# A change to a kernel

A Trainium2 kernel in raw Bass. Each change is traced through the code before it is run; then its result is given, and at the end why.

## The inputs

From the reference program:

~~~python
kernel_name = 'mk_audio_tower_d1_tok_audfeat1024_r4_d98b23'
~~~

The reference program's inputs, by name, type and shape:

~~~text
x: float32 [32, 750, 256]
L0_attn_Wq: float32 [256, 256]
L0_attn_Wk: float32 [256, 256]
L0_attn_Wv: float32 [256, 256]
L0_attn_Wb: float32 [256, 4]
L0_attn_conv_q_w: float32 [256, 4]
L0_attn_conv_k_w: float32 [256, 4]
L0_attn_conv_v_w: float32 [256, 4]
L0_attn_fir_short_w: float32 [4, 64, 3]
L0_attn_fir_long_w: float32 [4, 64, 63]
L0_attn_mlp_w1: float32 [288, 512]
L0_attn_mlp_b1: float32 [512]
L0_attn_mlp_w2: float32 [512, 16]
L0_attn_mlp_b2: float32 [16]
L0_attn_gate_log_temp: float32 [4]
L0_attn_o_norm_w: float32 [64]
L0_attn_Wo: float32 [256, 256]
L0_ffn_proj_w: float32 [6, 256]
L0_ffn_anchors: float32 [6, 6]
L0_ffn_routing_temp: float32 []
L0_ffn_w1: float32 [6, 256, 128]
L0_ffn_w2: float32 [6, 128, 256]
~~~

## The kernel

This version passes the check below. Parts that the changes do not touch are left out, as marked.

~~~python
from contextlib import ExitStack
import concourse.bass as bass
from concourse import mybir
F32 = mybir.dt.float32
ALU = mybir.AluOpType
ACT = mybir.ActivationFunctionType
AX = mybir.AxisListType
P = 128
D = 256
HALF = D // P
SEG, STEP = 256, 2
BLK = 3
T = BLK * P
NH, DH = 4, 64
NM = BLK * NH
CK, FS, FL = 4, 3, 63
MC = 2 * D // P
# ... lines 18 to 20 left out
NE, DE, ND = 6, 128, 6
SC = 32
NQ = P // SC
QT, KBT, KT, KTOK, VTOK = (n * HALF * T for n in range(5))
# ... lines 25 to 29 left out
class Signal:
    def __init__(self, sem, per, primed=1):
        self.sem, self.per, self.primed = sem, per, primed
    def now(self, it, k=None):
        return self.sem, (it + self.primed) * self.per + (self.per if k is None else k)
    def before(self, it, back=1):
        return self.sem, (it + (self.primed - back + 1)) * self.per
def even_heads_first(blk, h):
    return (h % 2) * (NM // 2) + blk * (NH // 2) + h // 2
def audio_tower(nc, x, w, out):
    NB = x.shape[0]
    NSYS = NB * NM * NQ // P
    with ExitStack() as ctx:
        def sem(name):
            return ctx.enter_context(nc.semaphore(name))
        def banks():
            return [c.enter_context(nc.psum_tensor(f"bank{n}", [P, 512], F32)) for n in range(8)]
        signals = []
        def signal(name, per=1, primed=1):
            signals.append(Signal(sem(name), per, primed))
            return signals[-1]
# ... lines 51 to 59 left out
        bank = banks()
        def sb(name, shape):
            return ctx.enter_context(nc.sbuf_tensor(name, shape, F32))
        ident = sb("ident", [P, P])
        upper = sb("upper", [P, 2 * P])
        expanded = ctx.enter_context(nc.semaphore("expanded"))
# ... lines 66 to 93 left out
def first_phase(nc, x, w, shared, v_all):
    NB, dram, bank, ident, upper, expanded = (shared[k] for k in ("NB", "dram", "bank", "ident", "upper", "expanded"))
    with ExitStack() as c:
        def sb(name, shape):
            return c.enter_context(nc.sbuf_tensor(name, shape, F32))
        signals = []
        def signal(name, per=1, primed=1):
            signals.append(Signal(c.enter_context(nc.semaphore(name)), per, primed))
            return signals[-1]
        loaded = c.enter_context(nc.semaphore("p1_weights"))
# ... lines 104 to 236 left out
        with nc.Block() as block:
# ... lines 238 to 294 left out
            def _(pe):
                def transpose_x(n, s, pair):
                    pe.wait_ge(*x_loaded[s].now(pair))
                    pe.wait_ge(*xnT0_copied.before(n))
                    pe.wait_ge(*xnT1_copied.before(n))
# ... lines 300 to 305 left out
                def scores(n):
                    pe.wait_ge(*xT01_copied.now(n))
                    pe.wait_ge(*xT2_copied.now(n))
                    pe.wait_ge(*h_ready.before(n))
# ... lines 310 to 344 left out
                def head_values(it, s):
                    pe.wait_ge(*sq_ready.now(it))
                    pe.wait_ge(*at_copied.before(it))
# ... lines 348 to 438 left out
            def _(act):
                def copy(dst, src):
                    return act.activation(dst, src, ACT.Copy)
                def copy_xT(n):
                    act.wait_ge(*xT_ready.now(n, 1))
                    copy(xT[:, 0:2, :, :].rearrange("p b a t -> p (b a t)"), bank[0][:, :]).then_inc(xT01_copied.sem, 1)
                def exp_scores(n):
                    act.wait_ge(*negmax_ready.now(n))
                    for b in range(BLK):
                        act.activation(E[:, b, :], bank[2][:, b * P:(b + 1) * P], ACT.Exp, bias=negmax[:, b:b + 1],
                                       scale=float(D) ** -0.5, accum_out=rs[:, b:b + 1]).then_inc(probs_ready.sem, 1)
                def copy_probsT(n):
                    act.wait_ge(*probsT_ready.now(n))
                    copy(PT[:, :, :].rearrange("p b t -> p (b t)"), bank[1][:, 0:T]).then_inc(probsT_copied.sem, 1)
                def divide_attn(n, s, pair):
# ... lines 454 to 456 left out
                    act.wait_ge(*h_stored[s].before(pair))
                    for b in range(BLK):
                        act.activation(H[:, b, :], attn_bank[b // 2][:, (b % 2) * D:(b % 2 + 1) * D], ACT.Copy,
                                       scale=rinv[:, b:b + 1]).then_inc(h_ready.sem, 1)
                def copy_xnT(n, s):
                    act.wait_ge(*xnT_ready.now(n, 1))
                    copy(chans(pb[s], XNT)[:, 0, :], bank[1][:, 0:T]).then_inc(xnT0_copied.sem, 1)
                def exp_beta(n):
                    act.wait_ge(*hvk_ready.now(n))
                    act.wait_ge(*beta_step.before(n))
                    act.activation(eb[:, :].rearrange("p (b h) -> p b h", b=BLK),
                                   hvk[:, :, 2 * NH:],
                                   ACT.Exp, scale=-1.0).then_inc(eb_ready.sem, 1)
# ... lines 470 to 473 left out
                def silu(it, s, j):
                    dst = (chans(pa[s], QT), chans(pa[s], KT), VT)[j // 2]
                    act.wait_ge(*conv_step.now(it, 6 * (j // 2) + 5 + j % 2))
                    if j == 4:
                        act.wait_ge(*fir_step.before(it))
                        act.wait_ge(*vtok_ready.before(it))
                    act.activation(dst[:, j % 2, :], Y[:, j, :], ACT.Silu).then_inc(silu_done.sem, 1)
                def body(a=None, b=None, c=None, s=0, apair=None, bpair=None):
                    if a is not None:
                        copy_xT(a)
                    if c is not None:
                        act.wait_ge(*hv_ready.now(c))
                        copy(HVT[:, :], bank[6][0:HV, 0:T]).then_inc(hv_copied.sem, 1)
# ... lines 487 to 489 left out
                    if c is not None:
# ... lines 491 to 493 left out
                        copy(field(pa[s], KTOK)[:, 2 * D:], bank[7][:, 0:D]).then_inc(ktok_copied.sem, 1)
# ... lines 495 to 503 left out
                    if c is not None:
                        act.wait_ge(*kbT_ready.now(c, 1))
                        copy(chans(pa[s], KBT)[:, 0, :], bank[6][:, 0:T]).then_inc(kbT0_copied.sem, 1)
# ... lines 507 to 510 left out
                    if c is not None:
                        act.wait_ge(*fs_ready.now(c))
                        act.wait_ge(*fs_stored.before(c))
                        copy(fsk[:, 0:2 * D], bank[6][:, :])
                        copy(fsk[:, 2 * D:], bank[7][:, 0:D]).then_inc(fs_copied.sem, 1)
                    if b is not None:
                        act.wait_ge(*pack_stored[1 - s].before(bpair))
# ... lines 518 to 520 left out
                        act.wait_ge(*ssq_ready.before(b))
# ... lines 522 to 537 left out
            def _(dve):
# ... lines 539 to 598 left out
                def short_fir(it):
                    dve.wait_ge(*silu_done.now(it, 6))
                    dve.wait_ge(*fs_ready.before(it))
# ... lines 602 to 609 left out
                def mask_a(it, part):
                    if part == 0:
                        dve.wait_ge(*at_stored.before(it))
                    m = (4, 2)[part]
                    dve.wait_ge(*at_ready.now(it, part + 1))
                    for odd in range(2):
                        o = odd * NM // 2 + part * 4
                        dve.tensor_tensor(AT[:, o:o + m, :], bank[6 + odd][:, 0:m * P].rearrange("p (m t) -> p m t", m=m),
                                          upper[:, P:].unsqueeze(1).broadcast_to([P, m, P]), ALU.mult).then_inc(at_copied.sem, 1)
# ... lines 619 to 667 left out
            def _(pool):
# ... lines 669 to 671 left out
                def body(a=None, c=None, s=0):
                    if c is not None:
# ... lines 674 to 678 left out
                        pool.tensor_tensor(KB[:, :, :].rearrange("p b (h d) -> p (b h) d", h=NH),
                                           field(pa[s], KTOK).rearrange("p (m d) -> p m d", d=DH),
                                           kbs[:, :].unsqueeze(2).broadcast_to([P, NM, DH]), ALU.mult).then_inc(kb_ready.sem, 1)
# ... lines 682 to 694 left out
def third_phase_weights(nc, ctx):
    def sb(name, shape):
        return ctx.enter_context(nc.sbuf_tensor(name, shape, F32))
# ... lines 698 to 700 left out
    w2g = sb("w2g", [P, MC, 4 * NH])
# ... lines 702 to 704 left out
    router = sb("router", [P, HALF, NE])
# ... lines 706 to 710 left out
    loaded = ctx.enter_context(nc.semaphore("p3_weights"))
    return dict(w1g=w1g, w1s=w1s, b1g=b1g, w2g=w2g, b2g=b2g, wo=wo, onw=onw, router=router, anchors=anchors,
                rclip=rclip, w1e=w1e, w2e=w2e, itemp=itemp, loaded=loaded)
def load_third_phase_weights(nc, sp, w, tail):
    def load(dst, src):
        sp.dma_start(dst, src).then_inc(tail["loaded"], 16)
# ... lines 717 to 733 left out
def second_phase(nc, shared, v_all):
    NB, NSYS, dram, bank, expanded = (shared[k] for k in ("NB", "NSYS", "dram", "bank", "expanded"))
    CG = 8
    SG = 3
    with ExitStack() as c:
        def sb(name, shape):
            return c.enter_context(nc.sbuf_tensor(name, shape, F32))
        signals = []
        def signal(name, per=1, primed=1):
            signals.append(Signal(c.enter_context(nc.semaphore(name)), per, primed))
            return signals[-1]
# ... lines 745 to 761 left out
        with nc.Block() as block:
            @block.sync
            def _(sp):
                sp.wait_ge(expanded, 16 * P)
                with sp.Fori(0, D // CG // 2) as i:
                    for s in range(2):
                        it = i * 2 + s
                        sp.wait_ge(*fl_ready.before(it, 2))
                        sp.dma_start(toep[s][:, :, :], dram["toeplitz"][:, bass.ds(it * CG, CG), :]).then_inc(toep_loaded[s].sem, 16)
            @block.tensor
            def _(pe):
                with pe.Fori(0, D // CG // 2) as i:
                    for s in range(2):
                        it = i * 2 + s
                        pe.wait_ge(*toep_loaded[s].now(i))
                        pe.wait_ge(*fl_copied.before(it, 2))
# ... lines 778 to 815 left out
            def _(dve):
                for g in range(NSYS // SG):
# ... lines 818 to 822 left out
                    for j in range(1, SC - 1):
                        n = SC - 1 - j
                        pr = prod[:, 0:SG * j * n].rearrange("p (s j n) -> p s j n", s=SG, j=j)
                        dve.tensor_tensor(pr, X[:, :, 0:j, j:j + 1].broadcast_to([P, SG, j, n]),
                                          X[:, :, j:j + 1, j + 1:].broadcast_to([P, SG, j, n]), ALU.mult).then_inc(solve_step, 1)
# ... lines 828 to 832 left out
def third_phase(nc, w, out, shared, tail):
    NB, dram, bank, ident, upper = (shared[k] for k in ("NB", "dram", "bank", "ident", "upper"))
    with ExitStack() as c:
        def sb(name, shape):
            return c.enter_context(nc.sbuf_tensor(name, shape, F32))
        signals = []
        def signal(name, per=1, primed=1):
            signals.append(Signal(c.enter_context(nc.semaphore(name)), per, primed))
            return signals[-1]
        loaded = tail["loaded"]
# ... lines 843 to 845 left out
        w1g, w1s, b1g, w2g, b2g, wo, onw, router, anchors, rclip, w1e, w2e, itemp = (
# ... lines 847 to 856 left out
        R = sb("R", [P, NH, DH])
        W = sb("W", [P, NH, DH])
        S = sb("S", [P, NH // 2, DH])
# ... lines 860 to 866 left out
        YT = sb("YT", [P, HALF, T])
        GH = sb("GH", [P, MC, T])
# ... lines 869 to 872 left out
        SG = sb("SG", [P, BLK, 4, 2, NH])
        st1, st2, st3, st4 = (sb(f"st{n}", [P, 4, NM]) for n in range(4))
        L = sb("L", [P, NM, 4])
        WT = sb("WT", [P, NM, 4])
        m12, s12, r12 = (sb(f"m{n}", [P, NM]) for n in range(3))
# ... lines 878 to 884 stand in the diff
            return buf[:, at:at + HALF * T]
        def chans(buf, at):
# ... lines 887 to 914 left out
        std_ready = signal("std_ready")
        sgT_ready, sgT_copied = signal("sgT_ready"), signal("sgT_copied")
# ... lines 917 to 922 stand in the diff
        mix_step = signal("mix_step", 5)
        sq_ready, ss_ready, ms_ready = signal("q_sq_ready"), signal("ss_ready"), signal("ms_ready")
# ... lines 925 to 932 left out
        z_ready, q_ready = signal("z_ready"), signal("q_ready", primed=2)
        route_step = signal("route_step", 9)
        lr_ready, er_ready = signal("q_lr_ready"), signal("er_ready")
        we_step = signal("we_step", 4)
        hid_ready, he_ready = signal("hid_ready", NE), signal("he_ready", NE)
        eo_ready = signal("eo_ready", NE)
        acc_done = signal("acc_done", NE * BLK)
# ... lines 940 to 950 left out
        with nc.Block() as block:
            @block.sync
            def _(sp):
# ... lines 954 to 961 left out
                sp.wait_ge(loaded, 16 * 20)
            @block.scalar
            def _(act):
                act.wait_ge(loaded, 16 * 20)
                act.activation(s12[:, 0:NH], itemp[:, :], ACT.Abs).then_inc(setup_act, 1)
                act.wait_ge(setup_act, 1)
                act.activation(r12[:, 0:NH], s12[:, 0:NH], ACT.Exp, scale=-1.0).then_inc(setup_act, 1)
                act.wait_ge(setup, 1)
                act.activation(r12[:, NH:2 * NH], m12[:, 0:NH], ACT.Ln).then_inc(setup_act, 1)
            @block.vector
            def _(dve):
                dve.wait_ge(setup_act, 2)
                dve.tensor_scalar(m12[:, 0:NH], r12[:, 0:NH], 1.0, None, ALU.add).then_inc(setup, 1)
                dve.tensor_scalar(m12[:, NH:2 * NH], itemp[:, :], 0.0, 1e-4, ALU.max, ALU.add).then_inc(setup, 1)
                dve.wait_ge(setup_act, 3)
                dve.wait_ge(setup, 2)
                dve.tensor_tensor(s12[:, 0:NH], m12[:, NH:2 * NH], r12[:, NH:2 * NH], ALU.add).then_inc(setup, 1)
                dve.wait_ge(setup, 3)
                dve.reciprocal(itemp[:, :], s12[:, 0:NH]).then_inc(setup, 1)
# ... lines 981 to 993 left out
        with nc.Block() as block:
            @block.sync
            def _(sp):
# ... lines 997 to 1021 left out
                sp.wait_ge(*out_stored.before(NB))
            @block.tensor
            def _(pe):
                def head_rows(h):
                    return slice((h % 2) * DH, (h % 2 + 1) * DH)
                def products(n, s, k):
                    kT = chans(pa[s], KT)
                    qkb = pa[s][:, QT:QT + 2 * HALF * T].rearrange("p (f a t) -> p f a t", f=2, a=HALF)
                    if k < 2:
                        pe.wait_ge(*d_ready.before(n))
                    else:
                        pe.wait_ge(*masked.now(n, k - 1))
                    rows = slice((k % 2) * DH, (k % 2 + 1) * DH)
                    for j in range(2):
                        e = k // 2 * 2 + j
                        b, hh = e // 2, e % 2
                        mm = pe.matmul(bank[k % 2][:, j * 2 * P:(j + 1) * 2 * P],
                                       kT[rows, hh, b * P:(b + 1) * P], qkb[rows, :, hh, b * P:(b + 1) * P], start=True, stop=True)
                    mm.then_inc(qk_ready.sem, 1)
                def merge_a(n):
                    pe.wait_ge(loaded, 1)
# ... lines 1043 to 1049 left out
                def merge_b(n):
                    pe.wait_ge(loaded, 1)
                    pe.wait_ge(*p1_copied.now(n))
                    for m in range(NM):
                        for f in (0, 2 * SC):
                            u22 = UF[f + SC:f + 2 * SC, m, f + SC:f + 2 * SC]
                            mm = pe.matmul(bank[f // DH][f:f + SC, m * SC:(m + 1) * SC],
                                           P1[f + SC:f + 2 * SC, m, :], u22, start=True, stop=True, skip_group_check=True)
                            if f == 0:
                                mm = pe.matmul(bank[0][SC:2 * SC, m * SC:(m + 1) * SC], u22, P1[SC:2 * SC, m, :],
                                               start=True, stop=True, skip_group_check=True)
                    mm.then_inc(u12_ready.sem, 1)
                def merge_c(n):
                    pe.wait_ge(loaded, 1)
                    pe.wait_ge(*u12_copied.now(n))
                    for m in range(NM):
                        mm = pe.matmul(bank[m // 6][DH:P, (m % 6) * DH:(m % 6 + 1) * DH],
                                       ATM[0:DH, m, P + DH:2 * P], TL[0:DH, m, :], start=True, stop=True, skip_group_check=True)
                    mm.then_inc(p1b_ready.sem, 1)
                def merge_d(n):
                    pe.wait_ge(loaded, 1)
# ... lines 1071 to 1084 left out
                def q_state(n, s, b):
                    qT = chans(pa[s], QT)
# ... lines 1087 to 1092 left out
                def updates(n, b, e=None, k=None):
# ... lines 1094 to 1097 left out
                    for h in range(NH):
# ... lines 1099 to 1101 left out
                def state_update(n, s, b, e=None, k=None):
# ... lines 1103 to 1106 left out
                    for h in range(NH):
# ... lines 1108 to 1110 left out
                def outputs(n, b):
# ... lines 1112 to 1114 left out
                    for h in range(NH):
                        mm = pe.matmul(bank[h % 2][:, P + (h // 2) * DH:P + (h // 2 + 1) * DH],
                                       ATM[:, even_heads_first(b, h), 0:P], W[:, h, :],
                                       start=(b == 0 and h < 2), stop=True, skip_group_check=True)
# ... lines 1119 to 1125 stand in the diff
                    mm.then_inc(sgT_ready.sem, 1)
                def gate_x(s, m):
                    for a in range(HALF):
                        pe.matmul(mlp_bank[m][:, 0:T], w1g[:, a, m * P:(m + 1) * P], chans(pb[s], XNT)[:, a, :], start=(a == 0), stop=False)
                def gate_s(m):
                    pe.matmul(mlp_bank[m][:, 0:T], w1s[:, m * P:(m + 1) * P], SGT[:, :], start=False, stop=True)\
# ... lines 1132 to 1141 stand in the diff
                    for a in range(HALF):
                        for b in range(BLK):
                            m = b * NH + a * 2
                            mm = pe.transpose(bank[3 + a][:, b * P:(b + 1) * P],
                                              DL[s][:, m:m + 2, :].rearrange("p m d -> p (m d)"), ident[:, :])
                        mm.then_inc(onT_ready.sem, 1)
                def project_out(it):
                    pe.wait_ge(*onT0_copied.now(it))
                    pe.wait_ge(*onT1_copied.now(it))
                    for b in range(BLK):
                        for a in range(HALF):
                            mm = pe.matmul((bank[5], bank[3])[b // 2][:, (b % 2) * D:(b % 2 + 1) * D], ONT[:, a, b * P:(b + 1) * P],
                                           wo[:, a, :], start=(a == 0), stop=(a == HALF - 1))
                    mm.then_inc(wo_ready.sem, 1)
                def transpose_y(e):
                    pe.wait_ge(*y_ready.now(e))
                    for a in range(HALF):
                        for b in range(BLK):
                            mm = pe.transpose(bank[4 + a][:, b * P:(b + 1) * P],
                                              y[:, b * D + a * P:b * D + (a + 1) * P], ident[:, :])
                        mm.then_inc(yT_ready.sem, 1)
# ... lines 1163 to 1173 stand in the diff
                    if k:
                        pe.wait_ge(*he_ready.now(e, k))
                    else:
                        pe.wait_ge(*he_ready.before(e))
                    for a in range(HALF):
                        mm = pe.matmul(bank[6][:, 0:T], w1e[:, a, k, :], YT[:, a, :], start=(a == 0), stop=(a == HALF - 1))
                    mm.then_inc(hid_ready.sem, 1)
                def expert_out(e, k, n=None, b=None):
                    if b is not None:
                        pe.wait_ge(*w_copied.now(n, b + 1))
                    pe.wait_ge(*he_ready.now(e, k + 1))
                    if k:
                        pe.wait_ge(*acc_done.now(e, BLK * k))
                    else:
                        pe.wait_ge(*acc_done.before(e))
                    for b in range(BLK):
                        mm = pe.matmul(expert_bank(b), HE[k % 2][:, b * P:(b + 1) * P], w2e[:, k, :], start=True, stop=True)
# ... lines 1191 to 1238 stand in the diff
                            if have_e and b:
# ... lines 1240 to 1252 stand in the diff
                                state_update(n, o, b, e, k + 1)
# ... lines 1254 to 1269 stand in the diff
                body(n=1, it=0, s=0, npair=0, ipair=0)
                with pe.Fori(0, NB // 2 - 1) as i:
                    body(2 * i + 2, 2 * i + 1, 2 * i, 1, i + 1, i)
# ... lines 1273 to 1276 left out
            def _(act):
                def copy(dst, src):
                    return act.activation(dst, src, ACT.Copy)
                def blocks(n, rows, width):
                    return bank[n][rows, 0:384].rearrange("p (m c) -> p m c", c=width)
                def copy_update(n, b):
                    act.wait_ge(*w_ready.now(n, b + 1))
                    if b == 0:
                        act.wait_ge(*o_ready.before(n))
                    else:
                        act.wait_ge(*o_ready.now(n, b))
                    copy(W[:, :, :].rearrange("p h d -> p (h d)"), bank[2][:, 0:D]).then_inc(w_copied.sem, 1)
                def gelu_gate(it, m):
                    act.wait_ge(*mlp_ready.now(it, m + 1))
                    act.activation(GH[:, m, :], mlp_bank[m][:, 0:T], ACT.Gelu, bias=b1g[:, m:m + 1]).then_inc(g1_ready.sem, 1)
                def gelu_expert(e, k):
                    act.wait_ge(*hid_ready.now(e, k + 1))
                    if k >= 2:
                        act.wait_ge(*eo_ready.now(e, k - 1))
                    else:
                        act.wait_ge(*eo_ready.before(e))
                    act.activation(HE[k % 2][:, :], bank[6][:, 0:T], ACT.Gelu_apprx_tanh).then_inc(he_ready.sem, 1)
                def body(n=None, it=None, e=None, s=0):
                    if e is not None:
                        act.wait_ge(*yT_ready.now(e, 1))
                        act.wait_ge(*hid_ready.before(e))
                        copy(YT[:, 0, :], bank[4][:, 0:T]).then_inc(yT0_copied.sem, 1)
                    if it is not None:
                        act.wait_ge(*vmax_ready.now(it))
                        act.activation(SG[:, :, :, 1, :].rearrange("p b r h -> p r b h"),
# ... lines 1307 to 1313 stand in the diff
                    if it is not None:
                        act.wait_ge(*sgT_ready.now(it))
                        copy(SGT[:, :], bank[3][0:GATE_S, 0:T]).then_inc(sgT_copied.sem, 1)
                    if n is not None:
                        act.wait_ge(*p1_ready.now(n))
                        copy(P1[SC:2 * SC, :, :], blocks(0, slice(SC, 2 * SC), SC))
                        copy(P1[3 * SC:P, :, :], blocks(1, slice(3 * SC, P), SC)).then_inc(p1_copied.sem, 1)
# ... lines 1321 to 1324 left out
                    if n is not None:
                        act.wait_ge(*u12_ready.now(n))
                        copy(UF[0:SC, :, SC:2 * SC], blocks(0, slice(0, SC), SC))
                        copy(TL[SC:2 * SC, :, 0:SC], blocks(0, slice(SC, 2 * SC), SC))
                        copy(UF[2 * SC:3 * SC, :, 3 * SC:P], blocks(1, slice(2 * SC, 3 * SC), SC)).then_inc(u12_copied.sem, 1)
                    if it is not None:
                        gelu_gate(it, 3)
                    if n is not None:
                        act.wait_ge(*p1b_ready.now(n))
                        copy(P1B[DH:P, 0:6, :], blocks(0, slice(DH, P), DH))
                        copy(P1B[DH:P, 6:NM, :], blocks(1, slice(DH, P), DH)).then_inc(p1b_copied.sem, 1)
# ... lines 1336 to 1348 stand in the diff
                    if n is not None:
                        copy_update(n, 1)
                    if it is not None:
                        act.wait_ge(*mix_step.now(it))
                        act.activation(ta[:, :], DL[s][:, :, :].rearrange("p m d -> p (m d)"), ACT.Square).then_inc(sq_ready.sem, 1)
                    if e is not None:
                        gelu_expert(e, 3)
                        gelu_expert(e, 4)
                    if n is not None:
                        copy_update(n, 2)
                    if e is not None:
                        gelu_expert(e, 5)
                    if it is not None:
                        act.wait_ge(*onT_ready.now(it, 1))
                        copy(ONT[:, 0, :], bank[3][:, 0:T]).then_inc(onT0_copied.sem, 1)
# ... lines 1364 to 1371 left out
            def _(dve):
                def mask(n, k):
                    e = (k % 2) * (NM // 2) + (k // 2) * 2
                    dve.wait_ge(*qk_ready.now(n, k + 1))
                    dve.tensor_tensor(ATM[:, e:e + 2, :], bank[k % 2][:, :].rearrange("p (m c) -> p m c", m=2),
                                      upper[:, :].unsqueeze(1).broadcast_to([P, 2, 2 * P]), ALU.mult).then_inc(masked.sem, 1)
                def transpose_diagonals(n):
                    dve.wait_ge(*uf_loaded.now(n))
                    dve.wait_ge(*p1b_copied.before(n))
# ... lines 1381 to 1390 left out
                def remainder(n, b):
                    dve.wait_ge(*r_ready.now(n, b))
                    for odd in range(2):
                        r = dve.tensor_tensor(R[:, odd::2, :], VB[:, b * NH + odd:(b + 1) * NH:2, :],
                                              bank[odd][:, 0:2 * DH].rearrange("p (m d) -> p m d", m=2), ALU.subtract)
                    r.then_inc(r_copied.sem, 1)
                def state(n, b):
                    dve.wait_ge(*s_ready.now(n, b + 1))
                    new = bank[6][:, T:T + 2 * DH].rearrange("p (m d) -> p m d", m=2)
                    if b == 0:
                        dve.tensor_copy(S[:, :, :], new).then_inc(s_copied.sem, 1)
                    else:
                        dve.tensor_tensor(S[:, :, :], S[:, :, :], new, ALU.add).then_inc(s_copied.sem, 1)
                def delta_out(n, s, b):
                    rq = pa[s][:, RQ:RQ + NM].rearrange("p (b h) -> p b h", b=BLK)
                    dve.wait_ge(*o_ready.now(n, b + 1))
                    for odd in range(2):
                        d = dve.tensor_tensor(DL[s][:, b * NH + odd:(b + 1) * NH:2, :],
                                              bank[odd][:, P:P + 2 * DH].rearrange("p (m d) -> p m d", m=2),
                                              rq[:, b, odd::2].unsqueeze(2).broadcast_to([P, 2, DH]), ALU.mult)
                    d.then_inc(d_ready.sem, 1)
                def branch_statistics(n, s):
# ... lines 1413 to 1417 left out
                    dve.wait_ge(*sgT_ready.before(n))
# ... lines 1419 to 1428 left out
                                             op0=ALU.mult, op1=ALU.add).then_inc(stat_step.sem, 1)
                    dve.wait_ge(*stat_step.now(n, 4))
                    dve.tensor_scalar(st1[:, :, :], st2[:, :, :], 1e-6, None, ALU.max).then_inc(vmax_ready.sem, 1)
# ... lines 1432 to 1438 stand in the diff
                    dve.tensor_tensor(lv, lv, itemp[:, :].unsqueeze(1).unsqueeze(3).broadcast_to([P, BLK, NH, 4]), ALU.mult)\
                        .then_inc(gate_step.sem, 1)
                    dve.wait_ge(*gate_step.now(it, 2))
                    dve.tensor_reduce(m12[:, :], L[:, :, :], AX.X, ALU.max).then_inc(gate_step.sem, 1)
                    dve.wait_ge(*gate_step.now(it, 3))
                    dve.tensor_tensor(L[:, :, :], L[:, :, :], m12[:, :].unsqueeze(2).broadcast_to([P, NM, 4]), ALU.subtract)\
                        .then_inc(lg_ready.sem, 1)
                def gate_weights(it):
# ... lines 1447 to 1451 left out
                    dve.tensor_tensor(WT[:, :, :], WT[:, :, :], r12[:, :].unsqueeze(2).broadcast_to([P, NM, 4]), ALU.mult)\
                        .then_inc(wt_step.sem, 1)
                def mix_own(it, s):
                    dve.wait_ge(*wt_step.now(it, 3))
                    dve.tensor_tensor(DL[s][:, :, :], DL[s][:, :, :], WT[:, :, 2:3].broadcast_to([P, NM, DH]), ALU.mult)\
                        .then_inc(mix_step.sem, 1)
                    dve.tensor_tensor(tc_[:, :, :], heads(fl[s], 0), WT[:, :, 1:2].broadcast_to([P, NM, DH]), ALU.mult)\
# ... lines 1459 to 1471 left out
                def residual(it, s):
# ... lines 1473 to 1475 left out
                    dve.wait_ge(*out_stored.before(it, 2))
# ... lines 1477 to 1489 left out
                def second_norm(e, s):
                    dve.wait_ge(*rstd_ready.now(e))
                    for b in range(BLK):
# ... lines 1493 to 1500 stand in the diff
                    dve.wait_ge(*route_step.now(e, 2))
                    dve.tensor_scalar(we[:, :, :], lg[:, :, :], -float(ND), 0.5, ALU.add, ALU.mult).then_inc(route_step.sem, 1)
                    dve.wait_ge(*route_step.now(e, 3))
                    dve.tensor_scalar(lg[:, :, :], we[:, :, :], rclip[:, 0:1], None, ALU.mult).then_inc(route_step.sem, 1)
                    dve.wait_ge(*route_step.now(e, 4))
                    other = lg[:, :, :].unsqueeze(2).broadcast_to([P, BLK, NE, NE])
                    own = lg[:, :, :].unsqueeze(3).broadcast_to([P, BLK, NE, NE])
                    dve.tensor_tensor(cmp[:, :, :, :], other, own, ALU.is_gt)
                    dve.tensor_tensor(eqs[:, :, :, :], other, own, ALU.is_equal)
                    dve.tensor_reduce(me[:, :], lg[:, :, :], AX.X, ALU.max).then_inc(route_step.sem, 1)
                    dve.wait_ge(*route_step.now(e, 5))
                    dve.tensor_tensor(eqs[:, :, :, :], eqs[:, :, :, :], before_e[:, :, :].unsqueeze(1).broadcast_to([P, BLK, NE, NE]), ALU.mult)\
                        .then_inc(route_step.sem, 1)
                    dve.tensor_tensor(rank[:, :, :], lg[:, :, :], me[:, :].unsqueeze(2).broadcast_to([P, BLK, NE]), ALU.subtract)\
                        .then_inc(lr_ready.sem, 1)
                    dve.wait_ge(*route_step.now(e, 6))
                    dve.tensor_tensor(cmp[:, :, :, :], cmp[:, :, :, :], eqs[:, :, :, :], ALU.add).then_inc(route_step.sem, 1)
                    dve.wait_ge(*route_step.now(e, 7))
                    dve.tensor_reduce(we[:, :, :], cmp[:, :, :, :], AX.X, ALU.add).then_inc(route_step.sem, 1)
                    dve.wait_ge(*route_step.now(e, 8))
                    dve.tensor_scalar(lg[:, :, :], we[:, :, :], 1.5, None, ALU.is_lt).then_inc(route_step.sem, 1)
                def routing_weights(e):
                    dve.wait_ge(*er_ready.now(e))
                    dve.wait_ge(*route_step.now(e, 9))
                    dve.tensor_tensor(ex[:, :, :], ex[:, :, :], lg[:, :, :], ALU.mult).then_inc(we_step.sem, 1)
                    dve.wait_ge(*we_step.now(e, 1))
                    dve.tensor_reduce(se[:, :], ex[:, :, :], AX.X, ALU.add).then_inc(we_step.sem, 1)
# ... lines 1528 to 1530 left out
                    dve.tensor_tensor(we[:, :, :], ex[:, :, :], re[:, :].unsqueeze(2).broadcast_to([P, BLK, NE]), ALU.mult)\
                        .then_inc(we_step.sem, 1)
                def add_expert(e, s, k):
                    if k == 0:
                        dve.wait_ge(*we_step.now(e, 4))
                    dve.wait_ge(*eo_ready.now(e, k + 1))
                    for b in range(BLK):
                        if k:
                            dve.wait_ge(*acc_done.now(e, BLK * (k - 1) + b + 1))
                        dve.scalar_tensor_tensor(out=HA[s][:, b, :], in0=expert_bank(b),
                                                 scalar=we[:, b, k:k + 1], in1=HA[s][:, b, :], op0=ALU.mult, op1=ALU.add)\
# ... lines 1542 to 1614 stand in the diff
                    body(2 * i + 2, 2 * i + 1, 2 * i, 1, i + 1)
                    body(2 * i + 3, 2 * i + 2, 2 * i + 1, 0, i + 1)
# ... lines 1617 to 1619 left out
            def _(pool):
                def body(n=None, it=None, e=None, s=0, npair=None):
                    o = 1 - s
                    if n is not None:
                        pool.wait_ge(*pa_loaded[o].now(npair))
                        pool.wait_ge(*r_copied.before(n))
                        pool.tensor_tensor(VB[:, :, :], heads(pa[o], VTOK),
                                           pa[o][:, VBS:VBS + NM].unsqueeze(2).broadcast_to([P, NM, DH]), ALU.mult)\
                            .then_inc(vb_ready.sem, 1)
                    if it is not None:
                        pool.wait_ge(*wt_step.now(it))
                        pool.tensor_tensor(ta[:, :].rearrange("p (m d) -> p m d", d=DH), heads(pb[s], FSF),
                                           WT[:, :, 0:1].broadcast_to([P, NM, DH]), ALU.mult).then_inc(fsw_ready.sem, 1)
                        pool.tensor_tensor(tb[:, :].rearrange("p (m d) -> p m d", d=DH), heads(pa[s], VTOK),
                                           WT[:, :, 3:4].broadcast_to([P, NM, DH]), ALU.mult).then_inc(vw_ready.sem, 1)
# ... lines 1635 to 1667 left out
~~~

## The check

Each version is built for the chip and then run in the instruction-level simulator with its race detector on. The run must end, and the outputs must be finite and agree with the reference within bounds. A version can fail by a data race, a semaphore race, a deadlock, NaN or inf, wrong values, a read of memory that it has not written, or a refusal by the build. The simulator fills memory that was never written with NaN and refuses most reads of bytes that still belong to an earlier tile.

## Change 1, to the kernel above

~~~diff
--- before.py
+++ after.py
@@ -878,7 +878,9 @@
         bst = sb("bst", [P, BLK, 6])
         bmv = sb("bmv", [P, BLK, 2])
         bv, br = (sb(f"b{n}", [P, BLK]) for n in range(2))
-        qr, lg, rank, ex, we = (sb(f"e{n}", [P, BLK, NE]) for n in range(5))
+        lg, rank, ex, we = (sb(f"e{n}", [P, BLK, NE]) for n in range(4))
+        LT = sb("LT", [4 * NH, T])
+        qT_ = sb("qT", [ND, T])
         cmp, eqs = (sb(f"c{n}", [P, BLK, NE, NE]) for n in range(2))
         me, se, re = (sb(f"g{n}", [P, BLK]) for n in range(3))
         def field(buf, at):
@@ -917,6 +919,8 @@
         mlp_ready, g1_ready = signal("mlp_ready", 4), signal("g1_ready", 4)
         logits_ready = signal("logits_ready")
         gate_step = signal("gate_step", 3)
+        lT_ready, lT_copied = signal("lT_ready"), signal("lT_copied")
+        qtok_ready = signal("qtok_ready")
         lg_ready, wexp_ready = signal("lg_ready"), signal("wexp_ready")
         wt_step = signal("wt_step", 3)
         fsw_ready, vw_ready = signal("fsw_ready"), signal("vw_ready")
@@ -1119,7 +1123,7 @@
                     mm.then_inc(o_ready.sem, 1)
                 def transpose_stats(it):
                     pe.wait_ge(*std_ready.now(it))
-                    pe.wait_ge(*q_ready.before(it))
+                    pe.wait_ge(*route_step.now(it - 1, 1))
                     for b in range(BLK):
                         mm = pe.transpose(bank[3][0:GATE_S, b * P:(b + 1) * P],
                                           SG[:, b, :, :, :].rearrange("p r m h -> p (r m h)"), ident[:, :])
@@ -1132,10 +1136,14 @@
                         .then_inc(mlp_ready.sem, 1)
                 def gate_out(it):
                     pe.wait_ge(*g1_ready.now(it))
-                    for b in range(BLK):
-                        for m in range(MC):
-                            mm = pe.matmul(bank[5][:, b * 4 * NH:(b + 1) * 4 * NH], GH[:, m, b * P:(b + 1) * P], w2g[:, m, :],
-                                           start=(m == 0), stop=(m == MC - 1))
+                    for m in range(MC):
+                        mm = pe.matmul(bank[5][0:4 * NH, 0:T], w2g[:, m, :], GH[:, m, :], start=(m == 0), stop=(m == MC - 1))
+                    mm.then_inc(lT_ready.sem, 1)
+                def transpose_logits(it):
+                    pe.wait_ge(loaded, 1)
+                    pe.wait_ge(*lT_copied.now(it))
+                    for b in range(BLK):
+                        mm = pe.transpose(bank[4][:, b * 4 * NH:(b + 1) * 4 * NH], LT[:, b * P:(b + 1) * P], ident[0:4 * NH, 0:4 * NH])
                     mm.then_inc(logits_ready.sem, 1)
                 def transpose_mixture(it, s):
                     pe.wait_ge(*on_ready.now(it))
@@ -1163,11 +1171,15 @@
                 def route(e):
                     pe.wait_ge(*yT0_copied.now(e))
                     pe.wait_ge(*yT1_copied.now(e))
-                    for b in range(BLK):
-                        for a in range(HALF):
-                            mm = pe.matmul(bank[3][:, b * NE:(b + 1) * NE], YT[:, a, b * P:(b + 1) * P], router[:, a, :],
-                                           start=(a == 0), stop=(a == HALF - 1))
+                    for a in range(HALF):
+                        mm = pe.matmul(bank[3][0:ND, 0:T], router[:, a, :], YT[:, a, :], start=(a == 0), stop=(a == HALF - 1))
                     mm.then_inc(z_ready.sem, 1)
+                def transpose_q(e):
+                    pe.wait_ge(loaded, 1)
+                    pe.wait_ge(*q_ready.now(e))
+                    for b in range(BLK):
+                        mm = pe.transpose(bank[3][:, b * ND:(b + 1) * ND], qT_[:, b * P:(b + 1) * P], ident[0:ND, 0:ND])
+                    mm.then_inc(qtok_ready.sem, 1)
                 def hidden(e, k, n=None, b=None):
                     if b is not None:
                         pe.wait_ge(*s_copied.now(n, b + 1))
@@ -1191,48 +1203,53 @@
                     mm.then_inc(eo_ready.sem, 1)
                 def body(n=None, it=None, e=None, s=0, npair=None, ipair=None):
                     o = 1 - s
-                    if n is not None:
+                    have_n, have_it, have_e = n is not None, it is not None, e is not None
+                    if have_n:
                         pe.wait_ge(*pa_loaded[o].now(npair))
                         products(n, o, 0)
                         products(n, o, 1)
-                    if e is not None:
+                        products(n, o, 2)
+                    if have_e:
                         transpose_y(e)
-                    if n is not None:
-                        products(n, o, 2)
+                    if have_n:
                         products(n, o, 3)
-                    if e is not None:
+                    if have_e:
                         route(e)
-                    if n is not None:
+                    if have_n:
                         products(n, o, 4)
+                    if have_e:
+                        transpose_q(e)
+                    if have_n:
                         pe.wait_ge(*vb_ready.now(n))
                         products(n, o, 5)
-                    if e is not None:
+                    if have_e:
                         hidden(e, 0)
-                    if it is not None:
+                    if have_it:
                         pe.wait_ge(*pb_loaded[s].now(ipair))
                         gate_x(s, 0)
                         gate_x(s, 1)
                         transpose_stats(it)
-                    if n is not None:
+                    if have_n:
                         merge_a(n)
-                    if it is not None:
+                    if have_it:
                         pe.wait_ge(*sgT_copied.now(it))
                         gate_s(0)
                         gate_s(1)
+                    if have_n:
+                        merge_b(n)
+                    if have_it:
                         gate_x(s, 2)
                         gate_s(2)
-                    if n is not None:
-                        merge_b(n)
-                    if it is not None:
+                    if have_n:
+                        merge_c(n)
+                    if have_it:
                         pe.wait_ge(*g1_ready.now(it, 1))
                         gate_x(s, 3)
                         gate_s(3)
-                    if n is not None:
-                        merge_c(n)
+                    if have_n:
                         merge_d(n)
-                    if it is not None:
+                    if have_it:
                         gate_out(it)
-                    have_n, have_e = n is not None, e is not None
                     for b in range(BLK):
                         k = 2 * b
                         if have_n:
@@ -1240,13 +1257,15 @@
                                 updates(n, b, e, k)
                             else:
                                 updates(n, b)
+                        if have_it and b == 0:
+                            transpose_logits(it)
                         if have_e:
                             hidden(e, k + 1)
                             if have_n:
                                 expert_out(e, k, n, b)
                             else:
                                 expert_out(e, k)
-                        if b == 2 and it is not None:
+                        if b == 2 and have_it:
                             transpose_mixture(it, s)
                         if have_n:
                             if b < 2 and have_e:
@@ -1254,16 +1273,17 @@
                             elif b < 2:
                                 state_update(n, o, b)
                             outputs(n, b)
+                        if b == 2 and have_it:
+                            project_out(it)
+                        if have_e:
+                            expert_out(e, k + 1)
                         if b < 2 and have_n:
                             kb_state(n, o, b + 1)
-                        if b == 2 and it is not None:
-                            project_out(it)
-                        if have_e:
-                            if b < 2 and have_n:
+                        if b < 2 and have_e:
+                            if have_n:
                                 hidden(e, k + 2, n, b)
-                            elif b < 2:
+                            else:
                                 hidden(e, k + 2)
-                            expert_out(e, k + 1)
                         if b < 2 and have_n:
                             q_state(n, o, b + 1)
                 body(n=0, s=1, npair=0)
@@ -1307,7 +1327,8 @@
                                        st1[:, :, :].rearrange("p r (b h) -> p r b h", b=BLK), ACT.Sqrt).then_inc(std_ready.sem, 1)
                     if e is not None:
                         act.wait_ge(*z_ready.now(e))
-                        act.activation(qr[:, :, :].rearrange("p b e -> p (b e)"), bank[3][:, 0:BLK * NE], ACT.Tanh, scale=1.0 / 0.3)\
+                        act.wait_ge(*qtok_ready.before(e))
+                        act.activation(qT_[:, :], bank[3][0:ND, 0:T], ACT.Tanh, scale=1.0 / 0.3)\
                             .then_inc(q_ready.sem, 1)
                         act.wait_ge(*lr_ready.now(e))
                         act.activation(ex[:, :, :], rank[:, :, :], ACT.Exp).then_inc(er_ready.sem, 1)
@@ -1336,13 +1357,17 @@
                         act.wait_ge(*u12b_ready.now(n))
                         copy(UF[0:DH, 0:6, DH:P], blocks(0, slice(0, DH), DH))
                         copy(UF[0:DH, 6:NM, DH:P], blocks(1, slice(0, DH), DH)).then_inc(u12b_copied.sem, 1)
+                    if it is not None:
+                        act.wait_ge(*lT_ready.now(it))
+                        act.wait_ge(*logits_ready.before(it))
+                        copy(LT[:, :], bank[5][0:4 * NH, 0:T]).then_inc(lT_copied.sem, 1)
                     if e is not None:
                         gelu_expert(e, 0)
+                    if n is not None:
+                        copy_update(n, 0)
                     if it is not None:
                         act.wait_ge(*lg_ready.now(it))
                         act.activation(WT[:, :, :], L[:, :, :], ACT.Exp).then_inc(wexp_ready.sem, 1)
-                    if n is not None:
-                        copy_update(n, 0)
                     if e is not None:
                         gelu_expert(e, 1)
                         gelu_expert(e, 2)
@@ -1432,7 +1457,7 @@
                 def gate_logits(it):
                     dve.wait_ge(*logits_ready.now(it))
                     dve.tensor_tensor(L[:, :, :].rearrange("p (b h) r -> p b (h r)", b=BLK),
-                                      bank[5][:, 0:BLK * 4 * NH].rearrange("p (b n) -> p b n", b=BLK),
+                                      bank[4][:, 0:BLK * 4 * NH].rearrange("p (b n) -> p b n", b=BLK),
                                       b2g[:, :].unsqueeze(1).broadcast_to([P, BLK, 4 * NH]), ALU.add).then_inc(gate_step.sem, 1)
                     dve.wait_ge(*gate_step.now(it, 1))
                     lv = L[:, :, :].rearrange("p (b h) r -> p b h r", b=BLK)
@@ -1493,8 +1518,9 @@
                         dve.tensor_scalar(y[:, b * D:(b + 1) * D], HA[s][:, b, :], bmv[:, b, 0:1], br[:, b:b + 1],
                                           ALU.subtract, ALU.mult).then_inc(y_ready.sem, 1)
                 def routing_logits(e):
-                    dve.wait_ge(*q_ready.now(e))
-                    dve.tensor_tensor(cmp[:, :, :, :], qr[:, :, :].unsqueeze(2).broadcast_to([P, BLK, NE, ND]),
+                    dve.wait_ge(*qtok_ready.now(e))
+                    q = bank[3][:, 0:BLK * ND].rearrange("p (b d) -> p b d", b=BLK)
+                    dve.tensor_tensor(cmp[:, :, :, :], q.unsqueeze(2).broadcast_to([P, BLK, NE, ND]),
                                       anchors[:, :, :].unsqueeze(1).broadcast_to([P, BLK, NE, ND]), ALU.mult).then_inc(route_step.sem, 1)
                     dve.wait_ge(*route_step.now(e, 1))
                     dve.tensor_reduce(lg[:, :, :], cmp[:, :, :, :], AX.X, ALU.add).then_inc(route_step.sem, 1)
@@ -1542,73 +1568,77 @@
                             .then_inc(acc_done.sem, 1)
                 def body(n=None, it=None, e=None, s=0, npair=None):
                     o = 1 - s
-                    if n is not None:
+                    have_n, have_it, have_e = n is not None, it is not None, e is not None
+                    if have_n:
                         mask(n, 0)
+                    if have_e:
+                        second_norm(e, o)
+                    if have_n:
                         mask(n, 1)
-                    if e is not None:
+                        mask(n, 2)
+                    if have_e:
                         dve.wait_ge(*yT_ready.now(e, 2))
                         dve.tensor_copy(YT[:, 1, :], bank[5][:, 0:T]).then_inc(yT1_copied.sem, 1)
-                    if n is not None:
-                        mask(n, 2)
+                    if have_n:
                         mask(n, 3)
-                    if it is not None:
+                    if have_it:
                         branch_statistics(it, s)
-                    if n is not None:
+                    if have_n:
                         mask(n, 4)
                         mask(n, 5)
-                    if e is not None:
+                    if have_e:
                         routing_logits(e)
-                    if n is not None:
+                    if have_n:
                         transpose_diagonals(n)
-                    if e is not None:
+                    if have_e:
                         routing_weights(e)
-                    if n is not None:
+                    if have_n:
                         input_stats(n, o, npair)
-                    if it is not None:
+                    if have_it:
                         gate_logits(it)
-                    if it is not None:
+                    if have_e:
+                        add_expert(e, o, 0)
+                    if have_n:
+                        state(n, 0)
+                        delta_out(n, o, 0)
+                    if have_it:
                         gate_weights(it)
                         mix_own(it, s)
-                    if e is not None:
-                        add_expert(e, o, 0)
-                    if n is not None:
-                        state(n, 0)
-                        delta_out(n, o, 0)
+                    if have_n:
                         remainder(n, 1)
-                    if it is not None:
+                    if have_e:
+                        add_expert(e, o, 1)
+                    if have_it:
                         mix_add(it, s, 2, tc_[:, :, :])
-                    if e is not None:
-                        add_expert(e, o, 1)
-                    if it is not None:
+                    if have_e:
+                        add_expert(e, o, 2)
+                    if have_n:
+                        state(n, 1)
+                        delta_out(n, o, 1)
+                    if have_it:
                         dve.wait_ge(*fsw_ready.now(it))
                         mix_add(it, s, 3, ta[:, :].rearrange("p (m d) -> p m d", d=DH))
+                    if have_n:
+                        remainder(n, 2)
+                    if have_it:
                         dve.wait_ge(*vw_ready.now(it))
                         mix_add(it, s, 4, tb[:, :].rearrange("p (m d) -> p m d", d=DH))
-                    if e is not None:
-                        add_expert(e, o, 2)
-                    if n is not None:
-                        state(n, 1)
-                        delta_out(n, o, 1)
-                        remainder(n, 2)
-                    if it is not None:
+                    if have_e:
+                        add_expert(e, o, 3)
+                    if have_it:
                         mean_squares(it)
-                    if e is not None:
-                        add_expert(e, o, 3)
-                    if it is not None:
+                    if have_e:
+                        add_expert(e, o, 4)
+                    if have_it:
                         normed_mixture(it, s)
-                    if e is not None:
-                        add_expert(e, o, 4)
-                    if it is not None:
                         dve.wait_ge(*onT_ready.now(it, 2))
                         dve.tensor_copy(ONT[:, 1, :], bank[4][:, 0:T]).then_inc(onT1_copied.sem, 1)
-                    if n is not None:
+                    if have_n:
                         delta_out(n, o, 2)
-                    if it is not None:
+                    if have_it:
                         residual(it, s)
-                    if e is not None:
+                    if have_e:
                         add_expert(e, o, 5)
-                    if it is not None:
-                        second_norm(it, s)
                 body(n=0, s=1, npair=0)
                 body(n=1, it=0, s=0, npair=0)
                 with dve.Fori(0, NB // 2 - 1) as i:
~~~

### Trace

1. Hunks in order.
 - SBUF: `qr` goes; `LT` [16, 384] and `qT_` [6, 384] come.
 - Semaphores: `lT_ready`, `lT_copied`, `qtok_ready`, each per 1.
 - `transpose_stats`: its wait becomes `route_step.now(it - 1, 1)`.
 - `gate_out`: transposed logits go to bank 5 rows 0:16; the new `transpose_logits` writes bank 4 columns 0:48.
 - `route`: transposed output to bank 3 rows 0:6; the new `transpose_q` writes bank 3 columns 0:18.
 - PE `body`: products(2), merge_b, merge_c, gate_x/gate_s, `expert_out(e, k + 1)`, `kb_state` and `hidden(e, k + 2)` change places.
 - ACT: tanh into `qT_`, a copy into `LT`, and `copy_update(n, 0)` ahead of the WT exp.
 - DVE: `gate_logits` reads bank 4, `routing_logits` reads bank 3, and `body` is reordered, with `second_norm` moved to the next body.

2. New operands. `router[:, a, :]` against `YT[:, a, :]` contracts over 128 and gives 6 x 384 fp32, inside one bank. `w2g[:, m, :]` gives 16 x 384. The transposes take 16 or 6 rows with `ident` cut to match. `routing_logits` has one PSUM input (`q`) and one SBUF input (`anchors`); the Trainium skill's PSUM page allows VectorE at most one PSUM tensor. ND = NE = 6, so `cmp` fits. SBUF growth is about 3 KiB a partition, less 72 bytes. Legal.

3. Does `qT_` or `LT` get read before it is written, or overwritten early? `transpose_q` waits `q_ready.now(e)`: primed 2, so e = 0 needs 3, which the first tanh supplies. The tanh waits `qtok_ready.before(e)`, value 1 at e = 0, the primed value, and 2 at e = 1, after the previous transposes. `LT` is guarded alike by `lT_copied.now(it)` and `logits_ready.before(it)`. Both close.

4. Does bank 3 stay clean? Sequence: `route` writes, ACT tanh reads, `transpose_q` writes after `q_ready`, DVE reads and raises `route_step` by 1, `transpose_stats` writes. The last wait at it = 1 is (0 + 1) * 9 + 1 = 10, exactly the first increment of e = 0 above the primed 9. At it = 0 it needs 1, already met, and no e runs then. Closed by `pe.wait_ge(*route_step.now(it - 1, 1))`.

5. Banks 4 and 5. `transpose_logits` waits `lT_copied`, and that copy waits `lT_ready`, which follows all four g1 increments. The next printed bank 4 writer is `transpose_mixture`, behind `on_ready`, which DVE raises in the normed mixture after `gate_logits`. No fault in the printed lines.

6. `second_norm(e, o)` in the next body: it + 1 flips s, so o is the s of the body that made HA. Its wait is on the rstd of the previous Pool body. `mask(n, 0)` precedes it and needs only product 0; PE issues products 0, 1, 2 (the last needs `masked` 1) before `transpose_y`. No cycle there.

7. First half of the body with all three stages, first trip n = 2, it = 1, e = 0. NSYS = NB*12*4/128 must be a positive multiple of SG = 3 for the printed solve loop to cover the systems, so NB is at least 8 and this trip exists. `transpose_q` waits for the ACT tanh, which stands behind `vmax_ready`; DVE raises that after mask 3, and product 3 was issued before `route`. Mask 4 needs product 4, before `transpose_q`. Merges: `merge_b` needs `p1_copied`, gate 2 follows, `merge_c` needs `u12_copied`; ACT's `gelu_gate(3)` comes after that copy and PE issues gate 3 after `merge_c`, before `merge_d`. `lT` copy: `gate_out` is before it. No cycle.

8. Expert trip b = 0, k = 0. PE: updates(0), logits, hidden(1), expert_out(0), state_update(0), outputs(0), expert_out(1), kb_state(1), hidden(2), q_state(1). ACT: gelu 0, copy_update(0), WT exp, gelu 1, gelu 2. DVE: gate_logits, add_expert(0), state(0), delta_out(0), weights, mix_own, remainder(1). expert_out(1) needs `he_ready` 2 (gelu 1, after `lg_ready`) and `acc_done` 3 (add_expert(0)). Both are reachable before anything waits on kb_state(1). This trip closes.

9. Expert trip b = 1, k = 2. Question: does ACT reach gelu 3 in time? Printed ACT order after gelu 2: `copy_update(n, 1)`, then `act.wait_ge(*mix_step.now(it))`, then `gelu_expert(e, 3)`. The change leaves these lines alone. `mix_step` has per 5, so ACT needs all five mix increments of it = 1. `mix_own` starts the count, and `mix_add` with 2, 3, 4 finishes it; the definition of `mix_add` is left out, but its last call is the one numbered 4.

10. New DVE order from there: add_expert(1), mix_add 2, add_expert(2), state(1), delta_out(1), mix_add 3, **remainder(2)**, mix_add 4. `remainder(n, 2)` waits `r_ready.now(n, 2)`, the product that PE makes in `kb_state(n, o, 2)` (its body is left out; DVE reads its result in banks 0 and 1, and it is called for b + 1 = 1, 2, matching `remainder` 1 and 2).

11. New PE order at b = 1: updates(1), hidden(3), expert_out(2), state_update(1), outputs(1), **expert_out(3)**, kb_state(2). `expert_out(e, 3)` waits `he_ready.now(e, 4)`, raised by `gelu_expert(e, 3)` alone.

12. Following the chain: mix_add 4 on DVE stands behind remainder(2); that needs kb_state(2) on PE; that stands behind expert_out(3); that needs gelu 3 on ACT; that stands behind `mix_step.now(it)`; that needs mix_add 4. The cycle closes. In the passing order both remaining mix_adds came before add_expert(2) and remainder(2), and `kb_state` came before `expert_out(e, k + 1)`.

13. Could an engine slip past a wait? Each wait is an instruction in that engine's own stream, and the Trainium skill's overview page gives each engine one instruction stream, so DVE cannot run mix_add 4 ahead. Pool only supplies `fsw_ready` and `vw_ready` after `wt_step`, and does not break the chain. If `state_update(n, o, 1, e, 3)` also waits on `he_ready` 4, as its arguments suggest, the cycle closes earlier still, at state(1); that line is left out and is not needed.

14. Rest of the body: b = 2 is never reached in this trip. `project_out` and `normed_mixture` kept their signals.

15. Weighing: the operands, the new buffers and bank 3 hold up. The cycle among ACT, DVE and PE depends on program order and semaphore counts, not on timing, and occurs in the first body with n, it and e together. No earlier race stands in the printed lines. The forecast is a hang.

Verdict before the run: it deadlocks (chance of passing: 4 in 100).

### Result

The version deadlocked.

~~~text
DeadlockException: Deadlock detected!
simulate(): machine quiescent with 9 timeline(s) still parked — deadlock:
  Core 0: PE waits for ACT, ACT waits for DVE, DVE waits for PE.
  The program has branches, so an instruction said to be still to come may never run.
  Core 0: PE is stuck at I-4025 (EventSemaphore, just before kernel.py:1112): he_ready (Sem246) is 9 and must be >= 10. ACT I-4778 (Activation, kernel.py:1318) adds 1 on each pass of its loop, and ACT is stuck in that loop at I-4808; 23 more instructions would add to it.
  Core 0: ACT is stuck at I-4808 (Activation, kernel.py:1378): mix_step (Sem220) is 13 and must be >= 15. DVE I-5486 (TensorTensor, kernel.py:1481) adds 1 on each pass of its loop, and DVE is stuck in that loop at I-5532; 14 more instructions would add to it.
  Core 0: DVE is stuck at I-5532 (TensorTensor, kernel.py:1428): s_ready (Sem198) is 7 and must be >= 8. PE I-3969 (Matmult, kernel.py:1112) adds 1 on each pass of its loop, and PE is stuck in that loop at I-4025; 3 more instructions would add to it.
  Core 0: SP is stuck at I-6406 (FusedRegOps, just before kernel.py:948): w_ready (Sem196) is 11 and must be >= 12. PE I-3941 (Matmult, kernel.py:1103) adds 1 on each pass of its loop, and PE is stuck in that loop at I-4025; 5 more instructions w
~~~

## Trying a fix

Steps 12 and 13 found it, in the earlier form: PE lacks `he_ready` 10, ACT `mix_step` 15 (at 13), DVE `s_ready` 8 in `state(n, 1)`; the SP line is cut. Both last `mix_add` calls must precede `state(n, 1)`, which also clears `remainder(n, 2)` and keeps the new PE order.

~~~diff
--- before.py
+++ after.py
@@ -1613,15 +1613,13 @@
                     if have_e:
                         add_expert(e, o, 2)
-                    if have_n:
-                        state(n, 1)
-                        delta_out(n, o, 1)
                     if have_it:
                         dve.wait_ge(*fsw_ready.now(it))
                         mix_add(it, s, 3, ta[:, :].rearrange("p (m d) -> p m d", d=DH))
-                    if have_n:
-                        remainder(n, 2)
-                    if have_it:
                         dve.wait_ge(*vw_ready.now(it))
                         mix_add(it, s, 4, tb[:, :].rearrange("p (m d) -> p m d", d=DH))
+                    if have_n:
+                        state(n, 1)
+                        delta_out(n, o, 1)
+                        remainder(n, 2)
                     if have_e:
                         add_expert(e, o, 3)
~~~

With both calls ahead of `state(n, 1)`, `mix_step` reaches 15 from DVE and Pool work alone. ACT then runs `gelu_expert(e, 3)`, `he_ready` reaches 10, and PE passes `state_update`, `expert_out(e, 3)` and `kb_state(n, o, 2)`. No count or space changes. The risk is a fault that the hang hid: the b = 2 half, the moved `second_norm` in later trips, or a left-out wait. The printed order of the b = 2 half closes, so a pass is likely. Chance of passing: 85 in 100.

The patched version passed the check.

The run confirms that the ring is gone, and no fault that it hid shows in the simulator; the patched version was not run on a chip. The patch cures the fault. It gives up a part of the change: `mix_add` 3 and 4 no longer interleave with `state(n, 1)`, `delta_out(n, o, 1)` and `remainder(n, 2)`. "Must precede" is too strong: by the printed orders, `gelu_expert(e, 3)` ahead of ACT's wait for `mix_step` would also open the ring. "DVE and Pool work alone" is false: `add_expert(e, o, 2)` first needs PE's `expert_out`.

## Why change 1 failed

A wait cannot pass when its increments stand behind it in a ring of program orders; the code and the message give this rule. The ACT order also stood in the passing kernel. There DVE ran both `mix_add` calls before `add_expert(e, o, 2)`, so none of them stood behind PE work that waits for `gelu_expert(e, 3)`. A chip would hang too (not run): the Trainium skill's page on debugging hangs names unsatisfiable semaphore waits as a cause.

The trace in hindsight. The forecast of a hang was right. Steps 9 and 13 decided it and hold: step 9 found what ACT has queued behind its wait, and step 13 suggested the earlier closure from arguments whose wait is left out. The message settles that doubt.

The ring of steps 10 to 12, through `remainder(2)` and `expert_out(3)`, follows from the orders but is not the one met first.

Steps 9 and 10 leaned on the left-out bodies of `mix_add` and `kb_state`. Step 5 reached no full closure on bank 4, since `expert_bank` and `mlp_bank` are not printed; the patched version keeps those accesses and passed the simulator's check.

To carry over. When work on one engine's queue is reordered across other stages, follow each increment that now stands behind another wait to the other engines' waits for it, and check what those engines have queued behind such a wait. Here two `mix_add` calls moved behind `state(n, 1)`, while ACT still held `gelu_expert(e, 3)` behind `mix_step`.
